# A change to a kernel

A Trainium2 kernel in Tile for eight cores. Each change is traced through the code before it is run; then its result is given, and at the end why.

## The inputs

From the reference program:

~~~python
kernel_name = 'mk_prb_d1_jaxref_r8_880fde'
_drawn_inputs = setup_float32
def setup_float32(seed: int=0):
    np.random.seed(seed)
    _w = jnp.asarray
    def _L0_attn_setup():
        import jax, jax.numpy as jnp
        import numpy as np
        N_HEADS = 16
        D_HEAD = 128
        D_MODEL = 256
        MAXLEN = 256
        key = jax.random.key(0)
        ks = jax.random.split(key, 9)
        b, t = (2, 256)
        hd = N_HEADS * D_HEAD
        init = 0.02
        return {'x': jax.random.normal(ks[0], (b, t, D_MODEL), dtype=jnp.float32), 'Wq': jax.random.normal(ks[1], (D_MODEL, hd), dtype=jnp.float32) * init, 'bq': jnp.zeros((hd,), dtype=jnp.float32), 'Wk': jax.random.normal(ks[2], (D_MODEL, hd), dtype=jnp.float32) * init, 'bk': jnp.zeros((hd,), dtype=jnp.float32), 'Wv': jax.random.normal(ks[3], (D_MODEL, hd), dtype=jnp.float32) * init, 'bv': jnp.zeros((hd,), dtype=jnp.float32), 'Wo': jax.random.normal(ks[4], (hd, D_MODEL), dtype=jnp.float32) * init, 'bo': jnp.zeros((D_MODEL,), dtype=jnp.float32)}
    _L0_attn_in = _L0_attn_setup()
    def _L0_ffn_setup():
        import jax, jax.numpy as jnp
        import numpy as np
        TOPK = 6
        CAP = 128
        ROUTE_SCALE = 1.0
        key = jax.random.key(0)
        k = jax.random.split(key, 6)
        B, T, C = (2, 256, 256)
        E, H, HS = (64, 32, 64)
        std = 0.01
        return {'x': jax.random.normal(k[0], (B, T, C), jnp.float32), 'w_gate': jax.random.normal(k[1], (C, E), jnp.float32) * std, 'w_shared_up': jax.random.normal(k[2], (C, 2 * HS), jnp.float32) * std, 'w_shared_down': jax.random.normal(k[3], (HS, C), jnp.float32) * std, 'w_up': jax.random.normal(k[4], (E, C, 2 * H), jnp.float32) * std, 'w_down': jax.random.normal(k[5], (E, H, C), jnp.float32) * std}
    _L0_ffn_in = _L0_ffn_setup()
    _d = {'L0_attn_x': _L0_attn_in['x'], 'L0_attn_Wq': _L0_attn_in['Wq'], 'L0_attn_bq': _L0_attn_in['bq'], 'L0_attn_Wk': _L0_attn_in['Wk'], 'L0_attn_bk': _L0_attn_in['bk'], 'L0_attn_Wv': _L0_attn_in['Wv'], 'L0_attn_bv': _L0_attn_in['bv'], 'L0_attn_Wo': _L0_attn_in['Wo'], 'L0_attn_bo': _L0_attn_in['bo'], 'L0_ffn_w_gate': _L0_ffn_in['w_gate'], 'L0_ffn_w_shared_up': _L0_ffn_in['w_shared_up'], 'L0_ffn_w_shared_down': _L0_ffn_in['w_shared_down'], 'L0_ffn_w_up': _L0_ffn_in['w_up'], 'L0_ffn_w_down': _L0_ffn_in['w_down']}
    _x0 = _d['L0_attn_x']
    _d['L0_attn_x'] = jax.random.normal(jax.random.fold_in(jax.random.key(0), 1), (4, 1024, 256), dtype=_x0.dtype)
    del _x0
    return _d
def setup_float32(seed=0):
    import zlib
    import numpy as np
    out = dict(_drawn_inputs(seed))
    spreads = {'L0_attn_bq': (0.0, 0.8),
     'L0_attn_bk': (0.0, 0.8),
     'L0_attn_bv': (0.0, 0.1),
     'L0_attn_bo': (0.0, 0.1)}
    factors = {'L0_attn_Wq': 8.0,
     'L0_attn_Wk': 8.0,
     'L0_ffn_w_gate': 8.0,
     'L0_ffn_w_shared_up': 8.0,
     'L0_ffn_w_shared_down': 8.0,
     'L0_ffn_w_up': 8.0,
     'L0_ffn_w_down': 8.0}
    for name, (base, spread) in spreads.items():
        noise = np.random.default_rng([zlib.crc32(name.encode()), seed]).standard_normal(out[name].shape)
        drawn = base * np.exp(spread * noise) if base else spread * noise
        out[name] = jnp.asarray(drawn.astype(out[name].dtype))
    for name, factor in factors.items():
        out[name] = (out[name] * factor).astype(out[name].dtype)
    return out
def setup_inputs():
    return {k: jnp.asarray(v).astype(jnp.bfloat16) for k, v in setup_float32(0).items()}
~~~

## The kernel

This version passes the check below.

~~~python
import numpy as np
import concourse.bass as bass
from concourse import mybir
F32 = mybir.dt.float32
BF = mybir.dt.bfloat16
I32 = mybir.dt.int32
AF = mybir.ActivationFunctionType
ALU = mybir.AluOpType
AX = mybir.AxisListType
def input_shard_spec():
    e8 = ("core_a", "core_b", "hbm")
    return {
        "L0_attn_x": (("core_a", "core_b"), None, None),
        "L0_attn_Wk": (None, "hbm"),
        "L0_attn_bk": ("hbm",),
        "L0_attn_Wv": (None, "hbm"),
        "L0_attn_bv": ("hbm",),
        "L0_attn_Wo": ("hbm", None),
        "L0_ffn_w_up": (e8, None, None),
        "L0_ffn_w_down": (e8, None, None),
    }
def kernel(tc, ins, outs):
    nc = tc.nc
    with tc.sbuf_pool(name="c", bufs=1) as cp, tc.sbuf_pool(name="w", bufs=2) as wp, \
            tc.psum_pool(name="pb", bufs=2) as pb, tc.psum_pool(name="po", bufs=2) as po, \
            tc.psum_pool(name="p1", bufs=1) as p1:
        wrecv = cp.tile([128, 8, 32], BF, name="wrecv")
        precv = cp.tile([128, 8, 32], BF, name="precv")
        evs = [cp.tile([128, 8, 512], BF, name=f"ev{c}") for c in range(4)]
        bsr = cp.tile([128, 8, 1024], BF, name="bsr")
        moe_all = nc.dram_tensor("moe_all", [8192, 256], BF)
        xn_all = nc.dram_tensor("xn_all", [4096, 256], BF)
        with tc.collective(replica_groups=[list(range(8))], sems=10,
                           shared_outs=[wrecv[:], precv[:], moe_all[:, :], xn_all[:, :], bsr[:]] + [e[:] for e in evs]) as cc, \
                tc.manual_schedule():
            body(tc, nc, cc, ins, outs, cp, wp, pb, po, p1, wrecv, precv, evs, bsr, moe_all, xn_all)
def body(tc, nc, cc, ins, outs, cp, wp, pb, po, p1, wrecv, precv, evs, bsr, moe_all, xn_all):
    out = outs[0]
    x, Wq, bq, Wk, bk, Wv, bv, Wo, bo, wg, wsu, wsd, wup, wdn = [ins[k] for k in (
        "L0_attn_x", "L0_attn_Wq", "L0_attn_bq", "L0_attn_Wk", "L0_attn_bk", "L0_attn_Wv", "L0_attn_bv",
        "L0_attn_Wo", "L0_attn_bo", "L0_ffn_w_gate", "L0_ffn_w_shared_up", "L0_ffn_w_shared_down",
        "L0_ffn_w_up", "L0_ffn_w_down")]
    V, S, T, G = nc.vector, nc.scalar, nc.tensor, nc.gpsimd
    of = out[:, :, :].rearrange("b t c -> (b t) c")
    xf = x[0]
    SC = 1.0 / float(np.sqrt(np.float32(128)))
    sems = list(cc.sems)
    xb = cp.tile([128, 8, 256], BF, name="xb")
    nc.sync.dma_start(out=xb[:, 0:4], in_=xf[0:512, :].rearrange("(n p) c -> p n c", p=128))
    nc.scalar.dma_start(out=xb[:, 4:8], in_=xf[512:1024, :].rearrange("(n p) c -> p n c", p=128))
    S.preload_act_table_set("natural_log_exp_and_others")
    pid = nc.partition_id()
    half = pid % 2
    xo = cp.tile([128, 4, 256], BF, name="xo")
    nc.sync.dma_start(out=xo[:], in_=xf[bass.ds(half * 512, 512), :].rearrange("(n p) c -> p n c", p=128))
    wqv = cp.tile([128, 6144], BF, name="wqv")
    Wq_s = wqv[:, 0:4096].rearrange("p (k n) -> p k n", k=2)
    Wv_s = wqv[:, 4096:6144].rearrange("p (k n) -> p k n", k=2)
    nc.scalar.dma_start(out=Wv_s, in_=Wv[:, :].rearrange("(k p) n -> p k n", p=128))
    wg_s = cp.tile([128, 2, 64], BF, name="wg_s")
    nc.sync.dma_start(out=wg_s[:], in_=wg[:, :].rearrange("(k p) n -> p k n", p=128))
    bk_s = cp.tile([128, 8], BF, name="bk_s")
    nc.sync.dma_start(out=bk_s[:], in_=bk[:].rearrange("(j p) -> p j", p=128), allow_slow_non_contiguous=True)
    Wk_s = cp.tile([128, 2, 1024], BF, name="Wk_s")
    nc.sync.dma_start(out=Wk_s[:], in_=Wk[:, :].rearrange("(k p) n -> p k n", p=128))
    bq_s = cp.tile([128, 16], BF, name="bq_s")
    nc.sync.dma_start(out=bq_s[:], in_=bq[:].rearrange("(j p) -> p j", p=128), allow_slow_non_contiguous=True)
    for i in range(2):
        nc.sync.dma_start(out=Wq_s[:, :, 1024 * i:1024 * i + 1024], in_=Wq[:, 1024 * i:1024 * i + 1024].rearrange("(k p) n -> p k n", p=128))
    wsu_s = cp.tile([128, 2, 128], BF, name="wsu_s")
    nc.sync.dma_start(out=wsu_s[:], in_=wsu[:, :].rearrange("(k p) n -> p k n", p=128))
    wsd_s = cp.tile([64, 256], BF, name="wsd_s")
    nc.sync.dma_start(out=wsd_s[:], in_=wsd[:, :])
    wup_s = cp.tile([128, 2, 8, 64], BF, name="wup_s")
    for k in range(2):
        nc.sync.dma_start(out=wup_s[:, k], in_=wup[:, k * 128:(k + 1) * 128, :].rearrange("e p h -> p e h"))
    wdz = cp.tile([128, 4, 2, 256], BF, name="wdz")
    bv_s = cp.tile([128, 8], BF, name="bv_s")
    nc.sync.dma_start(out=bv_s[:], in_=bv[:].rearrange("(j p) -> p j", p=128), allow_slow_non_contiguous=True)
    bo_s = cp.tile([1, 256], BF, name="bo_s")
    nc.sync.dma_start(out=bo_s[:], in_=bo[:].rearrange("(o p) -> o p", o=1))
    Wo_s = cp.tile([128, 8, 256], BF, name="Wo_s")
    nc.sync.dma_start(out=Wo_s[:], in_=Wo[:, :].rearrange("(h p) n -> p h n", p=128))
    ones_b = cp.tile([128, 256], BF, name="ones_b")
    V.memset(ones_b[:], 1.0)
    eps = cp.tile([128, 1], F32, name="eps")
    V.memset(eps[:], 1e-5)
    onef = cp.tile([128, 1], F32, name="onef")
    V.memset(onef[:], 1.0)
    one1 = cp.tile([1, 128], BF, name="one1")
    V.memset(one1[:], 1.0)
    bt = cp.tile([128, 4, 32], BF, name="bt")
    V.memset(bt[:], 0.0)
    seg = cp.tile([128, 8, 32], BF, name="seg")
    V.memset(seg[:], 1.0)
    V.memset(seg[:, :, 0:1], 0.0)
    blk = cp.tile([128, 2, 4], BF, name="blk")
    V.memset(blk[:], 0.0)
    for e in range(4):
        V.memset(blk[32 * e:32 * e + 32, 0, e:e + 1], 1.0)
    ident = cp.tile([128, 128], BF, name="ident")
    G.affine_select(ident[:], ones_b[:, 0:128], pattern=[[-1, 128]], compare_op=ALU.is_equal, fill=0.0, base=0, channel_multiplier=1)
    ustr = cp.tile([128, 128], BF, name="ustr")
    G.affine_select(ustr[:], ones_b[:, 0:128], pattern=[[1, 128]], compare_op=ALU.is_gt, fill=0.0, base=0, channel_multiplier=-1)
    tri2 = cp.tile([128, 2, 128], BF, name="tri2")
    G.affine_select(tri2[:], ones_b[:].rearrange("p (a t) -> p a t", a=2), pattern=[[0, 2], [1, 128]], compare_op=ALU.is_ge, fill=0.0, base=0, channel_multiplier=-1)
    uinc = tri2[:, 0]
    iof = cp.tile([128, 128], BF, name="iof")
    G.iota(iof[:], pattern=[[1, 128]], base=0, channel_multiplier=0, allow_small_or_imprecise_dtypes=True)
    iop = cp.tile([128, 1], F32, name="iop")
    G.iota(iop[:], pattern=[[0, 1]], base=0, channel_multiplier=1, allow_small_or_imprecise_dtypes=True)
    i4 = cp.tile([128, 32, 4], F32, name="i4")
    G.iota(i4[:], pattern=[[4, 32], [1, 4]], base=0, channel_multiplier=0, allow_small_or_imprecise_dtypes=True)
    rowid = cp.tile([128, 8, 2, 4], F32, name="rowid")
    G.iota(rowid[:], pattern=[[1024, 8], [512, 2], [1, 4]], base=1, channel_multiplier=0, allow_small_or_imprecise_dtypes=True)
    vv = cp.tile([128, 8, 8, 130], BF, name="vv")
    G.memset(vv[:, :, :, 128:130], 1.0)
    G.memset(wdz[:], 0.0)
    basep = cp.tile([128, 8, 256], BF, name="basep")
    G.memset(basep[:], 0.0)
    wdn_v = wdn[:, :, :].rearrange("(g e) h d -> e h g d", e=4)
    for e in range(4):
        nc.sync.dma_start(out=wdz[32 * e:32 * e + 32, e], in_=wdn_v[e])
    warm = p1.tile([128, 512], F32, name="warm", tag="y")
    for i in range(14):
        T.matmul(warm[:, 0:256], lhsT=ones_b[:, 0:128], rhs=ones_b[:], start=True, stop=True)
    mvb = cp.tile([128, 8, 2], F32, name="mvb")
    rsb = cp.tile([128, 8], F32, name="rsb")
    nmr = cp.tile([128, 8], F32, name="nmr")
    xnT = cp.tile([128, 2, 1024], BF, name="xnT")
    xoT = cp.tile([128, 2, 512], BF, name="xoT")
    st = cp.tile([128, 8, 6], F32, name="st")
    def rstd(dst, var):
        S.activation(dst, var, AF.Ln, bias=eps[:, 0:1])
        S.activation(dst, dst, AF.Exp, scale=-0.5)
    def norm_v(i):
        V.tensor_scalar(xb[:, i], xb[:, i], mvb[:, i, 0:1], rsb[:, i:i + 1], op0=ALU.subtract, op1=ALU.mult)
    def norm_s(i):
        S.activation(xb[:, i], xb[:, i], AF.Identity, scale=rsb[:, i:i + 1], bias=nmr[:, i:i + 1])
    def transp4(src, i0):
        pt = pb.tile([128, 2, 4, 128], BF, name="pt", tag="big")
        for a in range(4):
            for k in range(2):
                T.transpose(pt[:, k, a], src[:, i0 + a, k * 128:(k + 1) * 128], ident[:])
        return pt
    def half_ln(g):
        sl = slice(4 * g, 4 * g + 4)
        rstd(rsb[:, sl], mvb[:, sl, 1])
    def half_norm(g):
        sl = slice(4 * g, 4 * g + 4)
        V.scalar_tensor_tensor(nmr[:, sl], mvb[:, sl, 0], -1.0, rsb[:, sl], op0=ALU.mult, op1=ALU.mult)
        norm_v(4 * g)
        norm_v(4 * g + 1)
        norm_s(4 * g + 2)
        norm_s(4 * g + 3)
        pt = transp4(xb, 4 * g)
        V.tensor_copy(xnT[:, 1, 512 * g:512 * g + 512], pt[:, 1].rearrange("p a t -> p (a t)"))
        S.activation(xnT[:, 0, 512 * g:512 * g + 512], pt[:, 0].rearrange("p a t -> p (a t)"), AF.Copy)
    for i in range(4):
        V.bn_stats(st[:, i], xb[:, i])
    for i in range(4):
        V.bn_aggr(mvb[:, i], st[:, i])
    half_ln(0)
    for i in range(4, 6):
        V.bn_stats(st[:, i], xb[:, i])
    half_norm(0)
    for i in range(6, 8):
        V.bn_stats(st[:, i], xb[:, i])
    for i in range(4, 8):
        V.bn_aggr(mvb[:, i], st[:, i])
    half_ln(1)
    kT = cp.tile([128, 8, 1024], BF, name="kT")
    qT = cp.tile([128, 8, 64, 16], BF, name="qT")
    bkf = cp.tile([128, 8], F32, name="bkf")
    bqf = cp.tile([128, 16], F32, name="bqf")
    xnoT = cp.tile([128, 2, 512], BF, name="xnoT")
    def projV(i, eng):
        q = pb.tile([128, 8, 128], F32, name="q", tag="big")
        for k in range(2):
            for c in range(2):
                T.matmul(q[:, 4 * c:4 * c + 4].rearrange("p h d -> p (h d)"), lhsT=xnT[:, k, i * 128:(i + 1) * 128], rhs=Wv_s[:, k, c * 512:(c + 1) * 512], start=k == 0, stop=k == 1)
        if eng is S:
            S.activation(vv[:, i, :, 0:128], q[:], AF.Copy)
        else:
            V.tensor_copy(vv[:, i, :, 0:128], q[:])
    def projK(h, eng):
        q = pb.tile([128, 1024], F32, name="q", tag="big")
        for k in range(2):
            for c in range(2):
                T.matmul(q[:, c * 512:(c + 1) * 512], lhsT=Wk_s[:, k, h * 128:(h + 1) * 128], rhs=xnT[:, k, c * 512:(c + 1) * 512], start=k == 0, stop=k == 1)
        if eng is S:
            S.activation(kT[:, h], q[:], AF.Identity, bias=bkf[:, h:h + 1])
        else:
            V.tensor_scalar(kT[:, h], q[:], bkf[:, h:h + 1], None, op0=ALU.add)
    def projQ(j, eng):
        q = pb.tile([128, 2, 512], F32, name="q", tag="big")
        for a in range(2):
            for k in range(2):
                T.matmul(q[:, a], lhsT=Wq_s[:, k, (j + a) * 128:(j + a + 1) * 128], rhs=xnoT[:, k], start=k == 0, stop=k == 1)
        if eng is S:
            for a in range(2):
                S.activation(qT[:, :, :, j + a], q[:, a].rearrange("p (h r) -> p h r", h=8), AF.Identity, bias=bqf[:, j + a:j + a + 1])
        else:
            V.tensor_tensor(qT[:, :, :, j:j + 2].rearrange("p h r j -> p j (h r)"), q[:], bqf[:, j:j + 2].unsqueeze(2).broadcast_to([128, 2, 512]), op=ALU.add)
    projV(0, S)
    pt = transp4(xo, 0)
    S.activation(xoT[:], pt[:].rearrange("p k a t -> p k (a t)"), AF.Copy)
    half_norm(1)
    projV(1, S)
    csum_s = cp.tile([128, 64], F32, name="csum_s")
    sc = cp.tile([128, 4, 64], F32, name="sc")
    lgt = po.tile([128, 5, 64], F32, name="lgt", tag="o")
    for k in range(2):
        T.matmul(lgt[:, 4], lhsT=ones_b[:, 0:128], rhs=wg_s[:, k], start=k == 0, stop=k == 1)
    for i in range(4):
        for k in range(2):
            T.matmul(lgt[:, i], lhsT=xoT[:, k, i * 128:(i + 1) * 128], rhs=wg_s[:, k], start=k == 0, stop=k == 1)
    mvo = cp.tile([128, 4, 2], F32, name="mvo")
    V.tensor_copy(mvo[:], mvb[:, bass.ds(half * 4, 4), :])
    rso = cp.tile([128, 4], F32, name="rso")
    V.tensor_copy(rso[:], rsb[:, bass.ds(half * 4, 4)])
    V.tensor_copy(csum_s[:], lgt[:, 4])
    V.tensor_copy(bkf[:], bk_s[:])
    for i in range(4):
        V.scalar_tensor_tensor(sc[:, i], csum_s[:], mvo[:, i, 0:1], lgt[:, i], op0=ALU.mult, op1=ALU.subtract)
    for i in range(4):
        S.activation(sc[:, i], sc[:, i], AF.Exp, scale=rso[:, i:i + 1])
    S.activation(sc[:], sc[:], AF.Ln, bias=onef[:, 0:1])
    S.activation(sc[:], sc[:], AF.Exp, scale=-1.0)
    xno = cp.tile([128, 4, 256], BF, name="xno")
    V.tensor_copy(xno[:], xb[:, bass.ds(half * 4, 4), :])
    projV(2, S)
    inc = cc.remote_dma_broadcast_einops(xn_all[:, :].rearrange("(r p i) c -> r p (i c)", r=8, p=128), xno[:].rearrange("p i c -> p (i c)"), remote_sem=sems[9], repeat="R P F -> S R P F")
    cc.wait_inc(sems[9], inc, acquire=[xn_all[:, :]])
    m8 = cp.tile([128, 4, 8], F32, name="m8")
    sr = cp.tile([128, 4, 64], F32, name="sr")
    wsum = cp.tile([128, 4], F32, name="wsum")
    for i in range(4):
        V.max(m8[:, i], sc[:, i])
    V.reduce_sum(wsum[:], m8[:, :, 0:6], axis=AX.X)
    V.memset(m8[:, :, 6:8], -3.0)
    V.reciprocal(wsum[:], wsum[:])
    projV(3, S)
    for i in range(4):
        V.match_replace(sr[:, i], m8[:, i], sc[:, i], -1e-30)
    V.tensor_tensor(sr[:], sc[:], sr[:], op=ALU.subtract)
    wsend = cp.tile([128, 8, 32], BF, name="wsend")
    V.tensor_tensor(wsend[:].rearrange("p r (k e) -> p k r e", k=4), sr[:].rearrange("p k (r e) -> p k r e", r=8),
                    wsum[:].unsqueeze(2).unsqueeze(3).broadcast_to([128, 4, 8, 8]), op=ALU.mult)
    inc = cc.remote_dma_broadcast_einops(wrecv[:], wsend[:], remote_sem=sems[0], rearrange="R P S F -> S P R F")
    cc.wait_inc(sems[0], inc, acquire=[wrecv[:]])
    projK(0, S)
    projK(1, S)
    for e in range(4):
        V.tensor_copy(bt[32 * e:32 * e + 32, e, :], ustr[32 * e:32 * e + 32, 32 * e:32 * e + 32])
    idv = ident[:].rearrange("p (b f) -> p b f", f=4)
    m3 = cp.tile([128, 1], F32, name="m3")
    V.reduce_sum(m3[:], idv[:, :, 3], axis=AX.X)
    V.tensor_scalar(blk[:, 1], blk[:, 0], m3[:, 0:1], 508.0, op0=ALU.mult, op1=ALU.mult)
    nust = cp.tile([128, 2, 128], BF, name="nust")
    V.tensor_scalar(nust[:, 0], ustr[:], -1.0, None, op0=ALU.add)
    V.tensor_scalar(nust[:, 1], ident[:], -256.0, None, op0=ALU.mult)
    V.tensor_copy(xnoT[:], xnT[:, :, bass.ds(half * 512, 512)])
    V.tensor_copy(bqf[:], bq_s[:])
    R = cp.tile([128, 2, 256], BF, name="R")
    projK(2, V)
    projK(3, S)
    projK(4, S)
    M0 = cp.tile([128, 8, 32], BF, name="M0")
    M0f = M0[:].rearrange("p e t -> p (e t)")
    wr_v = wrecv[:].rearrange("p r (k e) -> p e (r k)", k=4)
    V.tensor_scalar(M0[:], wr_v, 0.0, None, op0=ALU.is_gt)
    W0 = cp.tile([128, 8, 32], BF, name="W0")
    S.activation(W0[:], wr_v, AF.Copy)
    acps = po.tile([128, 2, 256], F32, name="acps", tag="o")
    for g in range(2):
        T.matmul(acps[:, g, 0:128], lhsT=M0[:, 4 * g:4 * g + 4, :].rearrange("p e t -> p (e t)"), rhs=uinc, start=True, stop=True)
    wps = p1.tile([128, 2, 128], BF, name="wps", tag="t")
    for g in range(2):
        T.transpose(wps[:, g], W0[:, 4 * g:4 * g + 4, :].rearrange("p e t -> p (e t)"), ident[:])
    tl = cp.tile([128, 2], BF, name="tl")
    V.tensor_copy(tl[:], acps[:, :, 127])
    projK(5, S)
    cps = p1.tile([128, 2], F32, name="cps", tag="y")
    T.matmul(cps[:], lhsT=bt[:].rearrange("p e t -> p (e t)"), rhs=tl[:], start=True, stop=True)
    V.tensor_scalar(R[:, :, 128:256], wps[:], 0.0, None, op0=ALU.max)
    ce = cp.tile([128, 3, 2], F32, name="ce")
    V.tensor_copy(ce[:, 0], cps[:])
    V.tensor_tensor(ce[:, 1], cps[:], tl[:], op=ALU.add)
    V.tensor_scalar(ce[:, 2], cps[:], 128.0, None, op0=ALU.min)
    GE = cp.tile([128, 2, 2, 128], BF, name="GE")
    OH = cp.tile([128, 2, 128], BF, name="OH")
    for g in range(2):
        for a in range(2):
            V.tensor_scalar(GE[:, a, g], iof[:], ce[:, a, g:g + 1], None, op0=ALU.is_ge)
    V.tensor_tensor(OH[:], GE[:, 0], GE[:, 1], op=ALU.subtract)
    for g in range(2):
        V.tensor_scalar(R[:, g, 0:128], acps[:, g, 0:128], ce[:, 2, g:g + 1], None, op0=ALU.add)
    projK(6, S)
    pstar = cp.tile([128, 8], F32, name="pstar")
    wslot = cp.tile([128, 8], F32, name="wslot")
    tfl = cp.tile([128, 8], F32, name="tfl")
    tok = cp.tile([128, 8], I32, name="tok")
    gsb = cp.tile([128, 8, 128], BF, name="gsb")
    tt = p1.tile([128, 2, 4], F32, name="tt", tag="y")
    for g in range(2):
        for a in range(2):
            T.matmul(tt[:, g], lhsT=GE[:, 1, g], rhs=blk[:, a], start=a == 0, stop=a == 1)
    jk = cp.tile([128, 128], F32, name="jk")
    xg = cp.tile([128, 8, 256], BF, name="xg")
    for q in range(2):
        for e in range(4 * q, 4 * q + 4):
            g, b0 = e // 4, 32 * (e % 4)
            gs = po.tile([128, 256], F32, name="gs", tag="o")
            T.matmul(gs[:], lhsT=OH[b0:b0 + 32, g, :], rhs=R[b0:b0 + 32, g, :], start=True, stop=True, tile_position=(b0, 0))
            V.tensor_scalar(jk[:], gs[:, 0:128], iop[:, 0:1], None, op0=ALU.is_le, op1=ALU.add, accum_out=pstar[:, e:e + 1])
            S.activation(gsb[:, e], gs[:, 128:256], AF.Copy)
            if e == 1:
                projK(7, S)
            if e == 5:
                projV(5, S)
        sl = slice(4 * q, 4 * q + 4)
        V.scalar_tensor_tensor(tfl[:, sl], pstar[:, sl], 4.0, tt[:, q], op0=ALU.mult, op1=ALU.add)
        V.tensor_scalar(tok[:, sl], tfl[:, sl], 4095.0, None, op0=ALU.min)
        projV(4 + 2 * q, S)
        for e in range(4 * q, 4 * q + 4):
            G.indirect_dma_start(out=xg[:, e], out_offset=None, in_=xn_all[:, :], in_offset=bass.IndirectOffsetOnAxis(ap=tok[:, e:e + 1], axis=0))
    ppos = po.tile([128, 2, 256], F32, name="ppos", tag="o")
    T.matmul(ppos[:, 1], lhsT=ones_b[:, 0:128], rhs=M0f, start=True, stop=True)
    T.matmul(ppos[:, 0], lhsT=nust[:, 0], rhs=M0f, start=True, stop=False)
    T.matmul(ppos[:, 0], lhsT=nust[:, 1], rhs=M0f, start=False, stop=True)
    cum = cp.tile([128, 256], F32, name="cum")
    V.tensor_tensor_scan(cum[:], seg[:].rearrange("p e t -> p (e t)"), ppos[:, 1], 0.0, op0=ALU.mult, op1=ALU.add)
    projV(7, S)
    V.tensor_tensor(cum[:], cum[:], ppos[:, 0], op=ALU.add)
    psend = cp.tile([128, 8, 32], BF, name="psend")
    V.tensor_scalar(psend[:].rearrange("p r (k e) -> p e (r k)", k=4), cum[:].rearrange("p (e t) -> p e t", e=8), 256.0, 128.0, op0=ALU.add, op1=ALU.min)
    inc = cc.remote_dma_broadcast_einops(precv[:], psend[:], remote_sem=sems[1], rearrange="R P S F -> S P R F")
    cc.wait_inc(sems[1], inc, acquire=[precv[:]])
    projQ(0, S)
    for e in range(8):
        V.scalar_tensor_tensor(jk[:], iof[:], pstar[:, e:e + 1], gsb[:, e, 0:128], op0=ALU.is_equal, op1=ALU.mult, accum_out=wslot[:, e:e + 1])
    projQ(2, S)
    gT = po.tile([128, 512], F32, name="gT", tag="o")
    yT = po.tile([128, 512], F32, name="yT", tag="o")
    for k in range(2):
        T.matmul(gT[0:64, :], lhsT=wsu_s[:, k, 64:128], rhs=xnoT[:, k], start=k == 0, stop=k == 1)
    for k in range(2):
        T.matmul(yT[0:64, :], lhsT=wsu_s[:, k, 0:64], rhs=xnoT[:, k], start=k == 0, stop=k == 1)
    es = cp.tile([64, 512], F32, name="es")
    S.activation(es[:], gT[0:64, :], AF.Exp, scale=-1.0)
    S.activation(es[:], es[:], AF.Ln, bias=onef[0:64, 0:1])
    S.activation(es[:], es[:], AF.Exp, scale=-1.0)
    projQ(4, V)
    V.tensor_tensor(es[:], es[:], gT[0:64, :], op=ALU.mult)
    hsT = cp.tile([64, 512], BF, name="hsT")
    V.tensor_tensor(hsT[:], es[:], yT[0:64, :], op=ALU.mult)
    projQ(6, S)
    projQ(8, V)
    cvp = p1.tile([128, 512], F32, name="cvp", tag="y")
    for h in range(8):
        T.matmul(cvp[0:1, 0:256], lhsT=bv_s[:, h:h + 1], rhs=Wo_s[:, h], start=h == 0, stop=h == 7)
    cv_s = cp.tile([1, 256], BF, name="cv_s")
    V.tensor_copy(cv_s[:], cvp[0:1, 0:256])
    cvb = cp.tile([128, 256], F32, name="cvb")
    base = cp.tile([128, 4, 256], F32, name="base")
    for q in range(2):
        acc = po.tile([128, 2, 256], F32, name="acc", tag="o")
        for a in range(2):
            i = 2 * q + a
            T.matmul(acc[:, a], lhsT=hsT[:, i * 128:(i + 1) * 128], rhs=wsd_s[:], start=True, stop=False)
            T.matmul(acc[:, a], lhsT=one1[:], rhs=bo_s[:], start=False, stop=True)
        V.tensor_tensor(base[:, 2 * q:2 * q + 2], acc[:], xo[:, 2 * q:2 * q + 2], op=ALU.add)
    projQ(10, S)
    cvq = p1.tile([128, 512], F32, name="cvq", tag="y")
    T.matmul(cvq[:, 0:256], lhsT=one1[:], rhs=cv_s[:], start=True, stop=True)
    V.tensor_copy(cvb[:], cvq[:, 0:256])
    projQ(12, V)
    projQ(14, S)
    xgT = xnT[:].rearrange("p k (e t) -> p k e t", e=8)
    sg = cp.tile([128, 8, 32], F32, name="sg")
    hb = cp.tile([128, 8, 32], BF, name="hb")
    hT = cp.tile([128, 2, 128], BF, name="hT")
    outr = xg
    def ffn_T(g):
        xt = p1.tile([128, 2, 4, 128], BF, name="xt", tag="y")
        for e in range(4):
            for k in range(2):
                T.transpose(xt[:, k, e], xg[:, 4 * g + e, k * 128:(k + 1) * 128], ident[:])
        V.tensor_copy(xgT[:, :, 4 * g:4 * g + 4], xt[:])
    def ffn_up():
        up = p1.tile([128, 8, 64], F32, name="up", tag="y")
        for e in range(8):
            for k in range(2):
                T.matmul(up[:, e], lhsT=xgT[:, k, e], rhs=wup_s[:, k, e], start=k == 0, stop=k == 1)
        S.activation(sg[:], up[:, :, 0:32], AF.Exp, scale=-1.0)
        S.activation(sg[:], sg[:], AF.Ln, bias=onef[:, 0:1])
        S.activation(sg[:], sg[:], AF.Exp, scale=-1.0)
        V.tensor_tensor(sg[:], sg[:], up[:, :, 0:32], op=ALU.mult)
        V.tensor_tensor(sg[:], sg[:], up[:, :, 32:64], op=ALU.mult)
        V.tensor_tensor(hb[:], sg[:], wslot[:].unsqueeze(2).broadcast_to([128, 8, 32]), op=ALU.mult)
    def ffn_hT():
        ht = p1.tile([128, 2, 128], BF, name="ht", tag="y")
        for k in range(2):
            T.transpose(ht[:, k], hb[:, 4 * k:4 * k + 4].rearrange("p e h -> p (e h)"), ident[:])
        V.tensor_copy(hT[:], ht[:])
    def ffn_down(q):
        g = q // 2
        dn = p1.tile([128, 2, 256], F32, name="dn", tag="y")
        for a in range(2):
            T.matmul(dn[:, a], lhsT=hT[:, g], rhs=wdz[:, 2 * (q % 2) + a, g], start=True, stop=True)
        V.tensor_copy(outr[:, 2 * q:2 * q + 2], dn[:])
    def ffn_send(g):
        inc = cc.remote_dma_broadcast_einops(moe_all[:, :].rearrange("(r g p e) c -> g r p (e c)", r=8, g=2, p=128)[g], outr[:, 4 * g:4 * g + 4].rearrange("p e c -> p (e c)"),
                                             remote_sem=sems[2 + g], repeat="R P F -> S R P F")
        cc.wait_inc(sems[2 + g], inc, acquire=[moe_all[:, :]])
    gath = wqv[:].rearrange("p (k j c) -> p k j c", k=4, j=6)
    rid = cp.tile([128, 4, 8, 8], F32, name="rid")
    vld = cp.tile([128, 4, 8, 8], BF, name="vld")
    r8 = cp.tile([128, 4, 8], F32, name="r8")
    ri8 = cp.tile([128, 4, 8], I32, name="ri8")
    def own_rows():
        G.memset(wqv[:], 0.0)
        pr_v = precv[:].rearrange("p r (k e) -> p k r e", k=4)
        V.tensor_scalar(vld[:], pr_v, 128.0, None, op0=ALU.is_lt)
        for k in range(4):
            V.scalar_tensor_tensor(rid[:, k], pr_v[:, k], 4.0, rowid[:].rearrange("p r g e -> p r (g e)"), op0=ALU.mult, op1=ALU.add)
        V.tensor_tensor(rid[:], rid[:], vld[:], op=ALU.mult)
        for k in range(4):
            V.max(r8[:, k], rid[:, k].rearrange("p r e -> p (r e)"))
        V.tensor_scalar(ri8[:], r8[:], -1.0, None, op0=ALU.add)
    def own_gather(k):
        for j in range(6):
            G.indirect_dma_start(out=gath[:, k, j], out_offset=None, in_=moe_all[:, :], in_offset=bass.IndirectOffsetOnAxis(ap=ri8[:, k, j:j + 1], axis=0),
                                 bounds_check=8191, oob_is_err=False)
    s3 = cp.tile([128, 3, 256], BF, name="s3")
    bsend = cp.tile([128, 4, 256], BF, name="bsend")
    def own_sum(k):
        V.tensor_tensor(s3[:], gath[:, k, 0:3], gath[:, k, 3:6], op=ALU.add)
        V.tensor_tensor(s3[:, 0], s3[:, 0], s3[:, 1], op=ALU.add)
        V.tensor_tensor(s3[:, 0], s3[:, 0], s3[:, 2], op=ALU.add)
        V.tensor_tensor(bsend[:, k], base[:, k], s3[:, 0], op=ALU.add)
    def own_send():
        inc = cc.remote_dma_broadcast_einops(bsr[:], bsend[:].rearrange("p k c -> p (k c)"), remote_sem=sems[4], repeat="R P F -> S P R F")
        cc.wait_inc(sems[4], inc, acquire=[bsr[:]])
        V.tensor_copy(basep[:, bass.ds(half * 4, 4), :], bsend[:])
    qf = qT[:].rearrange("p h r j -> p h (r j)")
    units = [(c, h) for c in (3, 2, 1, 0) for h in range(8)]
    strips_of = {}
    for c in range(4):
        order = [2 * c + 1] + list(range(2 * c, -1, -1))
        strips = [[]]
        col = 0
        for i in order:
            wdt = 128 if i == 2 * c + 1 else 256
            if col + wdt > 1024:
                strips.append([])
                col = 0
            strips[-1].append((i, col, 256 - wdt, wdt))
            col += wdt
        strips_of[c] = strips
    where = {}
    osbs = {}
    oTs = {}
    ys = {}
    ysbs = {}
    def emit_S(u, si):
        c, h = units[u]
        t0 = 256 * c
        strip = strips_of[c][si]
        n = strip[-1][1] + strip[-1][3]
        s_ps = pb.tile([128, 1024], F32, name="s_ps", tag="big")
        for (i, cl, off, wdt) in strip:
            lo = cl
            while lo < cl + wdt:
                hi = min(cl + wdt, (lo // 512 + 1) * 512)
                T.matmul(s_ps[:, lo:hi], lhsT=kT[:, h, i * 128:(i + 1) * 128], rhs=qf[:, h, t0 + off + lo - cl:t0 + off + hi - cl], start=True, stop=True)
                lo = hi
        pT = wp.tile([128, 1024], BF, name="pT", bufs=6)
        S.activation(pT[:, 0:n], s_ps[:, 0:n], AF.Exp, scale=SC)
        if si == 0:
            V.tensor_tensor(pT[:, 0:256], pT[:, 0:256], tri2[:].rearrange("p a t -> p (a t)"), op=ALU.mult)
        for (i, cl, off, wdt) in strip:
            where[u, i] = (pT, cl, off)
    def emit_AV(u):
        c, h = units[u]
        o_ps = po.tile([128, 2, 129], F32, name="o_ps", tag="o")
        for a in range(2):
            last = 2 * c + a
            seq = list(range(last, -1, -1))
            for n, i in enumerate(seq):
                pT, cl, off = where[u, i]
                a0 = cl + 128 * a - off
                T.matmul(o_ps[:, a], lhsT=pT[:, a0:a0 + 128], rhs=vv[:, i, h, 0:129], start=n == 0, stop=n == last)
        rl = wp.tile([128, 2], F32, name="rl")
        V.reciprocal(rl[:], o_ps[:, :, 128])
        osb = wp.tile([128, 2, 128], BF, name="osb", bufs=3)
        V.tensor_tensor(osb[:], o_ps[:, :, 0:128], rl[:].unsqueeze(2).broadcast_to([128, 2, 128]), op=ALU.mult)
        osbs[u] = osb
    def emit_T(u):
        ot = p1.tile([128, 2, 128], BF, name="ot", tag="t")
        for a in range(2):
            T.transpose(ot[:, a], osbs[u][:, a], ident[:])
        oT = wp.tile([128, 2, 128], BF, name="oT", bufs=7)
        S.activation(oT[:], ot[:], AF.Copy)
        oTs[u] = oT
    def send_ev(c):
        ev = evs[c]
        inc = cc.remote_dma_broadcast_einops(ev[:], ysbs[c][:].rearrange("p a c -> p (a c)"), remote_sem=sems[5 + c], repeat="R P F -> S P R F")
        cc.wait_inc(sems[5 + c], inc, acquire=[ev[:]])
    def emit_O(u):
        c, h = units[u]
        if h == 0:
            ys[c] = p1.tile([128, 2, 256], F32, name="y", tag="y")
        y = ys[c]
        for a in range(2):
            T.matmul(y[:, a], lhsT=oTs[u][:, a], rhs=Wo_s[:, h], start=(h == 0 and a == 0), stop=(h == 7 and a == 1), skip_group_check=True)
        if h == 7:
            ysb = wp.tile([128, 2, 256], BF, name="ysb")
            ysbs[c] = ysb
            if c == 0:
                V.tensor_tensor(ysb[:], y[:], basep[:, 0:2], op=ALU.add)
                send_ev(0)
            else:
                V.tensor_tensor(ysb[:], y[:], cvb[:].unsqueeze(1).broadcast_to([128, 2, 256]), op=ALU.add)
                if c > 1:
                    send_ev(c)
    def c1_send():
        V.tensor_tensor(ysbs[1][:], ysbs[1][:], basep[:, 2:4], op=ALU.add)
        send_ev(1)
        V.tensor_tensor(basep[:, 0:2], basep[:, 0:2], cvb[:].unsqueeze(1).broadcast_to([128, 2, 256]), op=ALU.add)
    fins = {}
    def pair_sum(c, b0=0, b1=4):
        fin = evs[c][:].rearrange("p (b d) (a c) -> p b d a c", d=2, a=2)[:, :, 0]
        fins[c] = fin
        for b in range(b0, b1):
            V.tensor_tensor(fin[:, b].rearrange("p a c -> p (a c)"), evs[c][:, 2 * b], evs[c][:, 2 * b + 1], op=ALU.add)
    def add_base(c):
        k0 = 2 * (c % 2)
        for b in range(4):
            V.tensor_tensor(fins[c][:, b].rearrange("p a c -> p (a c)"), fins[c][:, b].rearrange("p a c -> p (a c)"), bsr[:, 2 * b + 1, k0 * 256:k0 * 256 + 512], op=ALU.add)
    def store(c):
        t0 = 256 * c
        for b in range(4):
            nc.sync.dma_start(out=of[b * 1024 + t0:b * 1024 + t0 + 256, :].rearrange("(n p) c -> p n c", p=128), in_=fins[c][:, b])
    L = lambda f, *a: (lambda: f(*a))
    hooks = {
        (-2, "B"): [L(ffn_T, 0)],
        (-1, "B"): [L(ffn_T, 1)],
        (0, "B"): [ffn_up],
        (1, "B"): [ffn_hT, own_rows],
        (1, "C"): [L(ffn_down, 0)],
        (2, "B"): [L(ffn_down, 1), L(ffn_send, 0)],
        (2, "C"): [L(ffn_down, 2)],
        (3, "B"): [L(ffn_down, 3), L(ffn_send, 1)],
        (9, "A"): [L(own_gather, 0), L(own_gather, 1)],
        (14, "C"): [L(own_sum, 0), L(own_gather, 2), L(own_gather, 3)],
        (16, "C"): [L(pair_sum, 3)],
        (18, "C"): [L(own_sum, 1)],
        (23, "C"): [L(own_sum, 2)],
        (26, "C"): [L(pair_sum, 2)],
        (28, "C"): [L(own_sum, 3), own_send, c1_send],
    }
    N = len(units)
    ostart = 4
    nextO = 0
    for u in range(-2, N + 4):
        for f in hooks.get((u, "A"), []):
            f()
        if 0 <= u + 2 < N:
            for si in range(len(strips_of[units[u + 2][0]])):
                emit_S(u + 2, si)
        if 0 <= u - 2 < N:
            emit_T(u - 2)
        for f in hooks.get((u, "B"), []):
            f()
        if 0 <= u < N:
            emit_AV(u)
        for _ in range(2):
            if u >= ostart and nextO <= min(u - 3, N - 1):
                emit_O(nextO)
                nextO += 1
        for f in hooks.get((u, "C"), []):
            f()
    add_base(3)
    store(3)
    add_base(2)
    store(2)
    pair_sum(1)
    store(1)
    pair_sum(0)
    store(0)
~~~

## The check

Each version is built for the chip and then run in the instruction-level simulator with its race detector on. The run must end, and the outputs must be finite and agree with the reference within bounds. A version can fail by a data race, a semaphore race, a deadlock, NaN or inf, wrong values, a read of memory that it has not written, or a refusal by the build. The simulator fills memory that was never written with NaN and refuses most reads of bytes that still belong to an earlier tile. Tile gives a tile its slot at its first write; tiles of one tag take their slots in the order in which the code first writes them, while other ready work may be reordered; a deadlock over slots is found when the kernel is built. The race detector takes semaphore waits and drains, with what follows from them, as order. Queue order serves between TensorE's matmuls and transposes, except in the row-tile case below; on another engine it does not order a compute instruction's write after an earlier compute instruction's read, whatever the distance. It also counts as data races, when nothing orders them, two engines on one PSUM bank and 32-partition quadrant, reads included; two matmuls from different row tiles of one tiling mode into one bank and quadrant; and two Pool instructions in which different Q7 cores both read or both write the same 16 partitions, the cores being counted from each operand's start partition. A wait on an engine's compute instruction covers its earlier compute instructions. Most reads of SBUF or PSUM bytes last written under another tensor's name are refused, padding included.

## Change 1, to the kernel above

~~~diff
--- before.py
+++ after.py
@@ -1,6 +1,7 @@
 import numpy as np
 import concourse.bass as bass
 from concourse import mybir
+from concourse.replica_groups import get_cc_xor_peer_info
 F32 = mybir.dt.float32
 BF = mybir.dt.bfloat16
 I32 = mybir.dt.int32
@@ -34,6 +35,15 @@
                            shared_outs=[wrecv[:], precv[:], moe_all[:, :], xn_all[:, :], bsr[:]] + [e[:] for e in evs]) as cc, \
                 tc.manual_schedule():
             body(tc, nc, cc, ins, outs, cp, wp, pb, po, p1, wrecv, precv, evs, bsr, moe_all, xn_all)
+def to_rank0(tc, cc, dst, src, sem):
+    for arm in tc.SwitchCoreId([mybir.EngineType.Pool], n=128):
+        r = arm.logical % 8
+        peer = get_cc_xor_peer_info(arm.logical, r, node_id_4=arm.node_id_4)
+        cc.remote_dma(dst[:, r], src, remote_sem=sem, pid=peer.peer_pid, routing_id=peer.peer_routing_id,
+                      dma_engine_mask=peer.peer_dma_mask)
+        if r == 0:
+            n = sum(get_cc_xor_peer_info(arm.logical + q, q, node_id_4=arm.node_id_4).peer_dma_mask.bit_count() for q in range(8))
+            cc.wait_inc(sem, n, acquire=[dst[:]])
 def body(tc, nc, cc, ins, outs, cp, wp, pb, po, p1, wrecv, precv, evs, bsr, moe_all, xn_all):
     out = outs[0]
     x, Wq, bq, Wk, bk, Wv, bv, Wo, bo, wg, wsu, wsd, wup, wdn = [ins[k] for k in (
@@ -441,8 +451,7 @@
         V.tensor_tensor(s3[:, 0], s3[:, 0], s3[:, 2], op=ALU.add)
         V.tensor_tensor(bsend[:, k], base[:, k], s3[:, 0], op=ALU.add)
     def own_send():
-        inc = cc.remote_dma_broadcast_einops(bsr[:], bsend[:].rearrange("p k c -> p (k c)"), remote_sem=sems[4], repeat="R P F -> S P R F")
-        cc.wait_inc(sems[4], inc, acquire=[bsr[:]])
+        to_rank0(tc, cc, bsr, bsend[:].rearrange("p k c -> p (k c)"), sems[4])
         V.tensor_copy(basep[:, bass.ds(half * 4, 4), :], bsend[:])
     qf = qT[:].rearrange("p h r j -> p h (r j)")
     units = [(c, h) for c in (3, 2, 1, 0) for h in range(8)]
@@ -506,8 +515,7 @@
         oTs[u] = oT
     def send_ev(c):
         ev = evs[c]
-        inc = cc.remote_dma_broadcast_einops(ev[:], ysbs[c][:].rearrange("p a c -> p (a c)"), remote_sem=sems[5 + c], repeat="R P F -> S P R F")
-        cc.wait_inc(sems[5 + c], inc, acquire=[ev[:]])
+        to_rank0(tc, cc, ev, ysbs[c][:].rearrange("p a c -> p (a c)"), sems[5 + c])
     def emit_O(u):
         c, h = units[u]
         if h == 0:
@@ -529,20 +537,25 @@
         V.tensor_tensor(ysbs[1][:], ysbs[1][:], basep[:, 2:4], op=ALU.add)
         send_ev(1)
         V.tensor_tensor(basep[:, 0:2], basep[:, 0:2], cvb[:].unsqueeze(1).broadcast_to([128, 2, 256]), op=ALU.add)
-    fins = {}
-    def pair_sum(c, b0=0, b1=4):
-        fin = evs[c][:].rearrange("p (b d) (a c) -> p b d a c", d=2, a=2)[:, :, 0]
-        fins[c] = fin
-        for b in range(b0, b1):
-            V.tensor_tensor(fin[:, b].rearrange("p a c -> p (a c)"), evs[c][:, 2 * b], evs[c][:, 2 * b + 1], op=ALU.add)
+    def fin(c, b):
+        return evs[c][:, 2 * b]
+    def pair_sum(c):
+        for b in range(4):
+            V.tensor_tensor(fin(c, b), fin(c, b), evs[c][:, 2 * b + 1], op=ALU.add)
     def add_base(c):
         k0 = 2 * (c % 2)
         for b in range(4):
-            V.tensor_tensor(fins[c][:, b].rearrange("p a c -> p (a c)"), fins[c][:, b].rearrange("p a c -> p (a c)"), bsr[:, 2 * b + 1, k0 * 256:k0 * 256 + 512], op=ALU.add)
+            V.tensor_tensor(fin(c, b), fin(c, b), bsr[:, 2 * b + 1, k0 * 256:k0 * 256 + 512], op=ALU.add)
     def store(c):
         t0 = 256 * c
         for b in range(4):
-            nc.sync.dma_start(out=of[b * 1024 + t0:b * 1024 + t0 + 256, :].rearrange("(n p) c -> p n c", p=128), in_=fins[c][:, b])
+            nc.sync.dma_start(out=of[b * 1024 + t0:b * 1024 + t0 + 256, :].rearrange("(n p) c -> p n c", p=128), in_=fin(c, b).rearrange("p (n c) -> p n c", n=2))
+    def rank0_only(engines, *fs):
+        for arm in tc.SwitchCoreId(engines, n=128):
+            if arm.logical % 8 == 0:
+                for f in fs:
+                    f()
+    ET = mybir.EngineType
     L = lambda f, *a: (lambda: f(*a))
     hooks = {
         (-2, "B"): [L(ffn_T, 0)],
@@ -555,10 +568,10 @@
         (3, "B"): [L(ffn_down, 3), L(ffn_send, 1)],
         (9, "A"): [L(own_gather, 0), L(own_gather, 1)],
         (14, "C"): [L(own_sum, 0), L(own_gather, 2), L(own_gather, 3)],
-        (16, "C"): [L(pair_sum, 3)],
+        (16, "C"): [L(rank0_only, [ET.DVE], L(pair_sum, 3))],
         (18, "C"): [L(own_sum, 1)],
         (23, "C"): [L(own_sum, 2)],
-        (26, "C"): [L(pair_sum, 2)],
+        (26, "C"): [L(rank0_only, [ET.DVE], L(pair_sum, 2))],
         (28, "C"): [L(own_sum, 3), own_send, c1_send],
     }
     N = len(units)
@@ -582,11 +595,4 @@
                 nextO += 1
         for f in hooks.get((u, "C"), []):
             f()
-    add_base(3)
-    store(3)
-    add_base(2)
-    store(2)
-    pair_sum(1)
-    store(1)
-    pair_sum(0)
-    store(0)
+    rank0_only([ET.DVE, ET.SP], L(add_base, 3), L(store, 3), L(add_base, 2), L(store, 2), L(pair_sum, 1), L(store, 1), L(pair_sum, 0), L(store, 0))
~~~

### Trace

1. The hunks in order.
 - An import of `get_cc_xor_peer_info`.
 - New `to_rank0`: a Pool-only `SwitchCoreId`. Each arm sends `src` into `dst[:, r]` of one peer, and the arm with `r == 0` waits for `n`.
 - `own_send`: the broadcast into `bsr` on `sems[4]` becomes `to_rank0`.
 - `send_ev`: the broadcast into `evs[c]` on `sems[5 + c]` becomes `to_rank0`.
 - `fins` is replaced by `fin(c, b)`, used in `pair_sum`, `add_base` and `store`.
 - New `rank0_only` wraps DVE work at hooks 16 and 26, and the DVE and SP tail.
 No pool, tag, PSUM tile or tile size changes.

2. Peer of each send. `r = arm.logical % 8` and the second argument is `r`. Logical 0 gives 0^0 = 0, logical 5 gives 5^5 = 0, logical 7 gives 7^7 = 0. In a second group, logical 13 has r = 5 and 13^5 = 8, that group's base. Every core therefore targets the first core of its own group. Rank 0's own send goes to itself, as slot `S = R = 0` of the old broadcast also did.

3. Shapes. `dst[:, r]` is [128, 512] for `evs` and [128, 1024] for `bsr`. The sources are `ysb` as `p (a c)` = 2*256 = 512 and `bsend` as `p (k c)` = 4*256 = 1024. Each pair agrees. Slots 0 to 7 are disjoint, so two senders never write the same bytes.

4. Can rank 0's wait pass early, or never? The sender with rank q uses the mask from `get_cc_xor_peer_info(logical, q)`. The waiter sums `get_cc_xor_peer_info(arm.logical + q, q)` for q = 0..7, with `arm.logical` a multiple of 8. First trip: (0,0). Middle: (4,4). Last: (7,7). These are exactly the senders' calls, provided the group shares a `node_id_4`, and eight consecutive cores do on one chip. The total counts one increment per participating engine, which fits the Trainium skill's DMA page: each participating engine posts a +1 after its own data. Any total below `n` leaves some slice missing, and only the full sum passes. Whether the builder's remote increment is one per mask bit is decided in unseen lines.

5. Does one semaphore serve two sends? `sems[4]` carries `own_send` alone; `sems[5]` to `sems[8]` carry c = 0..3, each sent once. `sems[9]` stays with `xn_all`, 0 to 3 with the others. No wait can be met by another transfer's increments. On ranks 1 to 7 these semaphores are neither incremented nor awaited.

6. Could the Pool waits form a cycle? O(7) is emitted at u = 10, O(15) at u = 18, O(23) at u = 26 and O(31) at u = 34. `send_ev(3)` thus sits on Pool after `own_gather(0)` and `own_gather(1)` (u = 9) and before `own_gather(2)` (u = 14). Rank 0's Pool stalls until the eight sends of c = 3. Ranks 1 to 7 reach theirs after their `xn_all`, `wrecv`, `precv` and `moe_all` waits, whose sends rank 0 placed earlier: `ffn_send(1)` at u = 3. Nothing rank 0 sends later is awaited by any peer, because the remaining traffic is one-way. No cycle appears.

7. Is the acquired memory ordered for its readers? On rank 0 the Pool arm holds `cc.wait_inc(sem, n, acquire=[dst[:]])`. `pair_sum(3)` runs at 16 C, after u = 10; `pair_sum(2)` at 26 C, after u = 18. `c1_send` is at 28 C, O(31) at 34, and the tail follows both. Each DVE access to `evs` or `bsr` is traced after the acquire of that same tile, so Tile has a Pool-to-DVE dependency to turn into a semaphore. The two switches cover different engines, so the edge crosses two conditional blocks; the arms are chosen by the same core id, and both are taken on rank 0.

8. Do peers arrive before rank 0 is ready to receive? `bsr` and all four `evs` remain in `shared_outs`. Rank 0 touches none of them locally before the sends, so no earlier local access exists to collide with. Their bytes are placed in `cp`, bufs 1, and no other tile takes them.

9. Source reuse. `ysb` has two buffers: c = 3 takes slot 0, c = 2 slot 1, c = 1 slot 0 at u = 26, c = 0 slot 1 at u = 34. Slot 0's earlier reader is the remote send of u = 10, now inside a switch arm. Only one arm runs per core, and each arm has the same read of `ysbs[3]`, so the release has an accessor on every path. `c1_send` rewrites `ysbs[1]` before sending it, and `bsend` has no writer after its send; `V.tensor_copy(basep...)` only reads it beside the DMA.

10. The view change. The old `fin` split `(b d)` with d = 2 and took d = 0, which is slot 2b. The new `evs[c][:, 2 * b]` is the same 512 elements. `add_base(3)` has k0 = 2 and reads columns 512 to 1023 of `bsr[:, 2b+1]`; for c = 2, columns 0 to 511. `store` views 512 as (2, 256) against rows `(n p)`, n = 2: [128, 2, 256] both sides. The in-place adds have equal input and output patterns, and `tensor_tensor` has no two-port mode by the Trainium skill's VectorE page, so exact overlap is harmless. Both inputs start at partition 0.

11. Is the output complete? Rank 0 stores rows b*1024 + 256c for b = 0..3 and c = 3, 2, 1, 0, which is all 4096. Ranks 1 to 7 now write no output row, where the old code wrote all of `of` on each core. Which core's copy is compared is not in the printed lines. The kernel returns a replicated, full-size tensor, and a copy of one rank would suffice; a comparison of every copy would find unwritten memory.

12. SP work in an arm. On rank 0, SP stores each need DVE's final add. The order add_base, store, pair_sum, store is kept, with the accesses traced tile by tile. Other arms are empty, and nothing after the switch reads `out`.

13. Weighing. Address, slot, count and order agree in each trip followed. The riskiest new access is rank 0's DVE read of `evs[c]` written by eight separate senders, closed by `cc.wait_inc(sem, n, acquire=[dst[:]])` with `n` summed over the same eight masks. What remains open is the unwritten output on ranks 1 to 7 and the builder's handling of one-sided sends inside arms. A pass is the likelier forecast.

Verdict before the run: it passes the check (chance of passing: 70 in 100).

### Result

The version passed the check.

## Why change 1 passed

A near version read memory that it had not written, or went out of bounds:

~~~text
concourse.bass_interp.WorkerFailure: Worker process crashed during simulation: 2 (exit code 1), 3 (exit code 1), 5 (exit code 1), 6 (exit code 1), 7 (exit code 1), 8 (exit code 1)
Worker 2 raised RuntimeError: Attempt to read data for sbuf tensor ev3_114 (id: 11) accessed memory that's uninitialized
(The other workers' errors are in this exception's `raised`, and on stderr.)
~~~

From that version to this one:

~~~diff
--- before.py
+++ after.py
@@ -538,18 +538,23 @@
         send_ev(1)
         V.tensor_tensor(basep[:, 0:2], basep[:, 0:2], cvb[:].unsqueeze(1).broadcast_to([128, 2, 256]), op=ALU.add)
-    fins = {}
-    def pair_sum(c, b0=0, b1=4):
-        fin = evs[c][:].rearrange("p (b d) (a c) -> p b d a c", d=2, a=2)[:, :, 0]
-        fins[c] = fin
-        for b in range(b0, b1):
-            V.tensor_tensor(fin[:, b].rearrange("p a c -> p (a c)"), evs[c][:, 2 * b], evs[c][:, 2 * b + 1], op=ALU.add)
+    def fin(c, b):
+        return evs[c][:, 2 * b]
+    def pair_sum(c):
+        for b in range(4):
+            V.tensor_tensor(fin(c, b), fin(c, b), evs[c][:, 2 * b + 1], op=ALU.add)
     def add_base(c):
         k0 = 2 * (c % 2)
         for b in range(4):
-            V.tensor_tensor(fins[c][:, b].rearrange("p a c -> p (a c)"), fins[c][:, b].rearrange("p a c -> p (a c)"), bsr[:, 2 * b + 1, k0 * 256:k0 * 256 + 512], op=ALU.add)
+            V.tensor_tensor(fin(c, b), fin(c, b), bsr[:, 2 * b + 1, k0 * 256:k0 * 256 + 512], op=ALU.add)
     def store(c):
         t0 = 256 * c
         for b in range(4):
-            nc.sync.dma_start(out=of[b * 1024 + t0:b * 1024 + t0 + 256, :].rearrange("(n p) c -> p n c", p=128), in_=fins[c][:, b])
+            nc.sync.dma_start(out=of[b * 1024 + t0:b * 1024 + t0 + 256, :].rearrange("(n p) c -> p n c", p=128), in_=fin(c, b).rearrange("p (n c) -> p n c", n=2))
+    def rank0_only(engines, *fs):
+        for arm in tc.SwitchCoreId(engines, n=128):
+            if arm.logical % 8 == 0:
+                for f in fs:
+                    f()
+    ET = mybir.EngineType
     L = lambda f, *a: (lambda: f(*a))
     hooks = {
@@ -564,8 +569,8 @@
         (9, "A"): [L(own_gather, 0), L(own_gather, 1)],
         (14, "C"): [L(own_sum, 0), L(own_gather, 2), L(own_gather, 3)],
-        (16, "C"): [L(pair_sum, 3)],
+        (16, "C"): [L(rank0_only, [ET.DVE], L(pair_sum, 3))],
         (18, "C"): [L(own_sum, 1)],
         (23, "C"): [L(own_sum, 2)],
-        (26, "C"): [L(pair_sum, 2)],
+        (26, "C"): [L(rank0_only, [ET.DVE], L(pair_sum, 2))],
         (28, "C"): [L(own_sum, 3), own_send, c1_send],
     }
@@ -591,10 +596,3 @@
         for f in hooks.get((u, "C"), []):
             f()
-    add_base(3)
-    store(3)
-    add_base(2)
-    store(2)
-    pair_sum(1)
-    store(1)
-    pair_sum(0)
-    store(0)
+    rank0_only([ET.DVE, ET.SP], L(add_base, 3), L(store, 3), L(add_base, 2), L(store, 2), L(pair_sum, 1), L(store, 1), L(pair_sum, 0), L(store, 0))
~~~

The easiest break was a read of `evs` or `bsr` on a core that no longer receives them. After the change every core pushes only to its group's first core, since `arm.logical` with `r = arm.logical % 8` names the base, so on the other seven those tiles are never written. The near version left `pair_sum` and the tail running on all cores; worker 2 stopped with "Attempt to read data for sbuf tensor ev3_114 ... uninitialized". The first read of `evs[3]` in the code is `pair_sum(3)` at hook 16.

The passing version runs every such reader under `if arm.logical % 8 == 0:` in `rank0_only`.

On rank 0 the order comes from `cc.wait_inc(sem, n, acquire=[dst[:]])`. By the tools' settled rule it only declares the count: it holds no engine, and rank 0's later reads of `dst` wait for it. `n` sums `peer_dma_mask.bit_count()` over the eight senders' own calls, `get_cc_xor_peer_info(arm.logical + q, q)`, so it is met only when all eight slices have landed. Each `sems` slot still serves one transfer.

On a chip. No chip run of this version is shown, and a pass in the simulator leaves that open.

The trace in hindsight. The forecast was right. Steps 2, 4 and 7 carry it: one target per group, a full count, and readers behind the acquire; step 7 does not say that seven cores' reads had to go, which the near run shows.

Step 6 is false in "Rank 0's Pool stalls until the eight sends of c = 3": the declared wait executes nothing on Pool, and later accesses to `ev` wait for the count, so no stall exists; its no-cycle finding stands. Step 7 is false in the same way in "Tile has a Pool-to-DVE dependency": no Pool instruction carries the wait, and the DVE reads themselves wait for the declared count.

Step 5 is false in "On ranks 1 to 7 these semaphores are neither incremented nor awaited": their arms announce nothing, so the join of the switch pads their slots up to rank 0's total, and every announced count is waited for by the end of the kernel. The padding is also why the near version's reads after the join went ahead on unwritten bytes instead of waiting for ever.

The pass settles step 11's doubt about unwritten output on ranks 1 to 7 as far as this check goes, and step 4's guess of one increment per mask bit. Both rested on left-out lines.

To carry over. When a broadcast becomes a push to one core, list every reader of the received tile and check that each runs only on the core that receives, and that the awaited count sums all the senders' increments.
